# A change to a kernel

A Trainium2 kernel in Tile for eight cores. Each change is traced through the code before it is run; then its result is given, and at the end why.

## The inputs

From the reference program:

~~~python
kernel_name = 'mk_adaln_d1_jaxref_r4_3edea1'
~~~

The reference program's inputs, by name, type and shape, before any split over the cores:

~~~text
L0_attn_x: bfloat16 [8, 1024, 256]
L0_attn_Wq: bfloat16 [256, 256]
L0_attn_bq: bfloat16 [256]
L0_attn_Wk: bfloat16 [256, 256]
L0_attn_bk: bfloat16 [256]
L0_attn_Wv: bfloat16 [256, 256]
L0_attn_bv: bfloat16 [256]
L0_attn_Wp: bfloat16 [256, 256]
L0_attn_bp: bfloat16 [256]
L0_ffn_wqkv: bfloat16 [2, 256, 1536]
L0_ffn_q_scale: bfloat16 [2, 64]
L0_ffn_k_scale: bfloat16 [2, 64]
L0_ffn_wo: bfloat16 [2, 512, 256]
L0_ffn_ln_g: bfloat16 [2, 256]
L0_ffn_ln_b: bfloat16 [2, 256]
L0_ffn_w1: bfloat16 [2, 256, 1364]
L0_ffn_b1: bfloat16 [2, 1364]
L0_ffn_w2: bfloat16 [2, 682, 256]
L0_ffn_b2: bfloat16 [2, 256]
L0_c: bfloat16 [8, 256]
L0_wmod: bfloat16 [256, 1536]
~~~

## The kernel

This version passes the check below.

~~~python
import numpy as np
import ml_dtypes
import concourse.bass as bass
from concourse import mybir
from concourse.masks import make_identity
F32 = mybir.dt.float32
BF = mybir.dt.bfloat16
AF = mybir.ActivationFunctionType
OP = mybir.AluOpType
AX = mybir.AxisListType
NOSYNC = mybir.DependencyInfo(mybir.DependencyClass.NoSync, mybir.DependencyReason.DATA)
T, C, NT, NCH = 1024, 256, 8, 4
H, D = 16, 16
LH, LD = 8, 64
HID = 682
def input_shard_spec():
    ax = ("core_a", "core_b", "hbm")
    return {"L0_attn_x": (ax, None, None), "L0_c": (ax, None)}
class Eng:
    def __init__(self, eng, cost, name, per, fix):
        self.eng, self.cost, self.name, self.per, self.fix = eng, cost, name, per, fix
    def __getattr__(self, op):
        f = getattr(self.eng, op)
        def call(*a, **k):
            o = k.get("out", a[0] if a else None)
            n = 1
            for d in o.shape[1:]:
                n *= d
            if op == "tensor_reduce":
                n = 4 * n + 700
            self.cost[self.name] = self.cost.get(self.name, 0.0) + self.fix + self.per * n
            return f(*a, **k)
        return call
def _rope_tables():
    half = np.arange(0, LD, 2, dtype=np.float64)
    inv = 1.0 / 10000.0 ** (half / LD)
    t = np.arange(T, dtype=np.float64)
    fr = np.concatenate([t[:, None] * inv[None]] * 2, axis=-1)
    base = (half + 0.4 * LD) / (1.4 * LD)
    sc = base[None, :] ** ((t - T // 2) / 64.0)[:, None]
    sc = np.concatenate([sc, sc], axis=-1)
    sg = np.concatenate([-np.ones(LD // 2), np.ones(LD // 2)])[None]
    cos, sin = np.cos(fr), np.sin(fr) * sg
    tab = np.stack([cos * sc * 8.0, cos / sc, sin * sc * 8.0, sin / sc], axis=1)
    tab = tab.reshape(NT, 128, 4, LD).transpose(1, 0, 2, 3)
    return np.ascontiguousarray(tab).astype(ml_dtypes.bfloat16)
def kernel(tc, ins, outs):
    nc = tc.nc
    out = outs[0]
    I = {k[3:]: v for k, v in ins.items()}
    cost = {}
    S, SY, NG = nc.scalar, nc.sync, nc.gpsimd
    V = Eng(nc.vector, cost, "V", 0.0007, 0.09)
    G = Eng(nc.gpsimd, cost, "G", 0.0015, 0.14)
    PE = Eng(nc.tensor, cost, "P", 0.00052, 0.016)
    SA = Eng(nc.scalar, cost, "S", 0.00084, 0.07)
    def bc(ap, shape):
        return ap.to_broadcast(shape)
    with (
        tc.tile_pool(name="cst", bufs=1) as cst,
        tc.tile_pool(name="wk", bufs=2) as wk,
        tc.tile_pool(name="pp", bufs=3) as ppool,
        tc.tile_pool(name="dr", bufs=1, space=bass.MemoryType.DRAM) as drp,
        tc.tile_pool(name="ps", bufs=2, space=bass.MemoryType.PSUM) as ps,
    ):
        def ct(shape, dt, name, tag=None):
            return cst.tile(shape, dt, name=name, tag=tag or name)
        banks = {"a_done": False, "unit": None, "n": 0,
                 "of": {(0, 2): "bb", (1, 0): "ba", (1, 1): "ba", (0, 3): "bc", (1, 2): "bb", (1, 3): "bc"}}
        def bank(tag, shape, dt):
            return ps.tile(shape, dt, name=tag, tag=tag, bufs=2)
        def mmps(shape, dt=F32):
            u = banks["unit"]
            return bank(banks["of"].get(u, "ba") if banks["a_done"] else "ba", shape, dt)
        def scps(shape, dt=F32):
            banks["n"] += 1
            return bank("bb" if banks["n"] % 2 else "bc", shape, dt)
        act = {"since": [], "fence": None}
        def ACT(out_, in_, func, **kw):
            m = SA.activation(out_, in_, func, **kw)
            if func == AF.Copy:
                return m
            if act["fence"] is not None:
                tc.add_manual_dep(m.ins, act["fence"].ins.name, NOSYNC, reason="table set")
            act["since"].append(m)
            return m
        def load_exp_set():
            m = S.preload_act_table_set("natural_log_exp_and_others")
            for a in act["since"]:
                tc.add_manual_dep(m.ins, a.ins.name, NOSYNC, reason="table set")
            act["since"], act["fence"] = [], m
        load_exp_set()
        x = ct([128, NT, C], BF, "x")
        xv = I["attn_x"][0].rearrange("(t p) c -> p t c", p=128)
        RC, RQ, RK, RV = 0, 2, 4, 6
        rowa = ct([8, 128], BF, "rowa")
        wmod = [wk.tile([128, 2, 512], BF, name="wmod", tag="qk", bufs=3) for _ in range(3)]
        wmv = I["wmod"].rearrange("(k p) n -> p k n", p=128)
        wa = {}
        def load_wa(n, eng):
            wa[n] = ct([128, 2, C], BF, n)
            eng.dma_start(out=wa[n][:], in_=I["attn_" + n].rearrange("(k p) n -> p k n", p=128))
        def load_x(c):
            SY.dma_start(out=x[:, 2 * c:2 * c + 2, :], in_=xv[:, 2 * c:2 * c + 2, :])
        S.dma_start(out=rowa[0:2, :], in_=I["c"][0].rearrange("(k p) -> k p", p=128))
        load_x(0)
        for r, n in ((RQ, "bq"), (RK, "bk"), (RV, "bv")):
            S.dma_start(out=rowa[r:r + 2, :], in_=I["attn_" + n].rearrange("(k p) -> k p", p=128))
        SY.dma_start(out=wmod[0][:], in_=wmv[:, :, 0:512])
        load_wa("Wk", SY)
        load_wa("Wq", SY)
        load_x(1)
        load_wa("Wv", SY)
        for j in (1, 2):
            SY.dma_start(out=wmod[j][:], in_=wmv[:, :, j * 512:j * 512 + 512])
        load_wa("Wp", SY)
        bprow = ct([128, C], BF, "bprow")
        SY.dma_start(out=bprow[:], in_=I["attn_bp"][:].partition_broadcast(128))
        load_x(2)
        load_x(3)
        qkrow = ct([128, 2, 2, LD], BF, "qkrow")
        SY.dma_start(out=qkrow[:, :, 0, :], in_=I["ffn_q_scale"][:].partition_broadcast(128))
        SY.dma_start(out=qkrow[:, :, 1, :], in_=I["ffn_k_scale"][:].partition_broadcast(128))
        tabd = nc.inline_tensor(_rope_tables(), "rope_tab")
        tabb = ppool.tile([128, NT, 4, LD], BF, name="tabb", tag="P")
        SY.dma_start(out=tabb[:], in_=tabd[:])
        rowb = ct([32, 128], BF, "rowb")
        G.memset(rowb[:], 0.0)
        wqkv, wo, w1, w2 = [], [], [], []
        b2row = ct([128, 2, C], BF, "b2row")
        for l in range(2):
            wqkv.append(ct([128, 2, 1536], BF, f"wqkv{l}"))
            wo.append(ct([128, 4, C], BF, f"wo{l}"))
            w1.append(ct([128, 2, 12, 128], BF, f"w1{l}"))
            w2.append(ct([128, 6, C], BF, f"w2{l}"))
            tf = w1[l][:].rearrange("p k f n -> p k (f n)")
            G.memset(tf[:, :, 682:768], 0.0)
            G.memset(tf[:, :, 1450:1536], 0.0)
            G.memset(w2[l][:, 5, :], 0.0)
        def load_layer(l):
            SY.dma_start(out=wqkv[l][:], in_=I["ffn_wqkv"][l].rearrange("(k p) n -> p k n", p=128))
            SY.dma_start(out=wo[l][:], in_=I["ffn_wo"][l].rearrange("(k p) n -> p k n", p=128))
            tf = w1[l][:].rearrange("p k f n -> p k (f n)")
            w1v = I["ffn_w1"][l].rearrange("(k p) n -> p k n", p=128)
            SY.dma_start(out=tf[:, :, 0:682], in_=w1v[:, :, 0:682])
            SY.dma_start(out=tf[:, :, 768:1450], in_=w1v[:, :, 682:1364])
            SY.dma_start(out=w2[l][:, 0:5, :], in_=I["ffn_w2"][l, 0:640, :].rearrange("(k p) n -> p k n", p=128))
            SY.dma_start(out=w2[l][0:42, 5, :], in_=I["ffn_w2"][l, 640:682, :])
        load_layer(0)
        SY.dma_start(out=rowb[0:4, :], in_=I["ffn_ln_g"][:].rearrange("l (k p) -> (l k) p", p=128))
        SY.dma_start(out=rowb[4:8, :], in_=I["ffn_ln_b"][:].rearrange("l (k p) -> (l k) p", p=128))
        b1 = I["ffn_b1"]
        for l in range(2):
            for q, o in ((0, 0), (1, HID)):
                r = 8 + 12 * l + 6 * q
                SY.dma_start(out=rowb[r:r + 5, :], in_=b1[l, o:o + 640].rearrange("(k p) -> k p", p=128))
                SY.dma_start(out=rowb[r + 5:r + 6, 0:42], in_=b1[l:l + 1, o + 640:o + 682])
        SY.dma_start(out=b2row[:], in_=I["ffn_b2"][:].partition_broadcast(128))
        load_layer(1)
        def RL(l, what):
            return {"lg": 2 * l, "lb": 4 + 2 * l, "a": 8 + 12 * l, "g": 14 + 12 * l}[what]
        ident = ct([128, 128], BF, "ident")
        make_identity(nc, ident[:])
        par = ct([128, 2], F32, "par")
        pcol = ct([128, 8], F32, "pcol")
        G.memset(pcol[:], 1.0)
        G.affine_select(out=pcol[:], in_=pcol[:], pattern=[[-16, 8]], compare_op=OP.is_ge, fill=0.0, base=0, channel_multiplier=1)
        G.affine_select(out=pcol[:], in_=pcol[:], pattern=[[16, 8]], compare_op=OP.is_ge, fill=0.0, base=15, channel_multiplier=-1)
        maskd = ct([128, 128], BF, "maskd")
        G.memset(maskd[:], 0.0)
        G.affine_select(out=maskd[:], in_=maskd[:], pattern=[[1, 128]], compare_op=OP.is_ge, fill=-1e30, base=0, channel_multiplier=-1)
        mhalf = ct([128, 2], F32, "mhalf")
        V.memset(mhalf[:], -0.5)
        lnb = ct([128, 1], F32, "lnb")
        V.memset(lnb[:], float(0.5 * 16 * np.log(2.0)))
        pta = mmps([128, 8], BF)
        PE.transpose(pta[:], rowa[:], ident[0:8, 0:8])
        pca = ct([128, 8], F32, "pca")
        V.tensor_copy(pca[:], pta[:])
        sg = ct([128, 2], F32, "sg")
        ACT(sg[:], pca[:, 0:2], AF.Exp, scale=-1.0)
        V.tensor_scalar(out=sg[:], in0=sg[:], scalar1=1.0, scalar2=None, op0=OP.add)
        V.reciprocal(sg[:], sg[:])
        sf = ct([128, 2], F32, "sf")
        V.tensor_tensor(out=sf[:], in0=sg[:], in1=pca[:, 0:2], op=OP.mult)
        scol = ct([128, 4], BF, "scol")
        V.tensor_copy(scol[:, 0:2], sf[:])
        V.tensor_tensor(out=scol[:, 2:4], in0=sf[:], in1=scol[:, 0:2], op=OP.subtract)
        mc = mmps([128, 4])
        for j in range(2):
            for ft in range(2):
                for k in range(4):
                    PE.matmul(mc[:, 2 * j + ft:2 * j + ft + 1], lhsT=wmod[0][:, k % 2, j * 256 + ft * 128:j * 256 + ft * 128 + 128],
                              rhs=scol[:, k:k + 1], start=(k == 0), stop=(k == 3))
        sac = ct([128, 4], F32, "sac")
        V.tensor_copy(sac[:, 0:2], mc[:, 0:2])
        V.tensor_scalar(out=sac[:, 2:4], in0=mc[:, 2:4], scalar1=1.0, scalar2=None, op0=OP.add)
        V.tensor_reduce(out=par[:], in_=pcol[:].rearrange("p (a b) -> p b a", b=2), axis=AX.X, op=OP.add)
        bqm = ct([128, 2, 2], F32, "bqm")
        for ft in range(2):
            for p_ in range(2):
                V.tensor_tensor(out=bqm[:, ft, p_:p_ + 1], in0=pca[:, RQ + ft:RQ + ft + 1], in1=par[:, p_:p_ + 1], op=OP.mult)
        mrow = ct([128, 4, C], BF, "mrow")
        ga, sb, cb1, gb = (mrow[:, i, :] for i in range(4))
        bpg = ct([128, C], BF, "bpg")
        wpg = wa["Wp"]
        w2g = w2[1]
        pc = ct([128, 32], F32, "pc")
        tabs = [ct([128, NT, 4, LD], BF, f"tab{l}") for l in range(2)]
        def setup_rows():
            srep = wk.tile([128, 4, 128], BF, name="srep", tag="ge")
            V.tensor_copy(srep[:], bc(scol[:].unsqueeze(2), [128, 4, 128]))
            bvrep = wk.tile([128, 2, 128], BF, name="bvrep", tag="ge")
            V.tensor_copy(bvrep[:], bc(pca[:, RV:RV + 2].unsqueeze(2), [128, 2, 128]))
            bpp = mmps([128, C])
            for k in range(2):
                PE.matmul(bpp[:], lhsT=bvrep[:, k, :], rhs=wa["Wp"][:, k, :], start=(k == 0), stop=(k == 1))
            bpf = wk.tile([128, C], F32, name="bpf", tag="x2", bufs=3)
            V.tensor_tensor(out=bpf[:], in0=bpp[:], in1=bprow[:], op=OP.add)
            bpf2 = wk.tile([128, C], BF, name="bpf2", tag="bpf2", bufs=1)
            V.tensor_copy(bpf2[:], bpf[:])
            for hf in range(2):
                mr = mmps([128, 512])
                for k in range(4):
                    PE.matmul(mr[:], lhsT=srep[:, k, :], rhs=wmod[1 + hf][:, k % 2, :], start=(k == 0), stop=(k == 3))
                g0, o0 = (0, 1) if hf == 0 else (1, 0)
                gsl = mr[:, g0 * 256:g0 * 256 + 256]
                osl = mr[:, o0 * 256:o0 * 256 + 256]
                sgn = wk.tile([128, C], F32, name="sgn", tag="x2", bufs=3)
                mag = wk.tile([128, C], F32, name="mag", tag="x2", bufs=3)
                V.tensor_scalar(out=sgn[:], in0=gsl, scalar1=0.0, scalar2=2.0, op0=OP.is_ge, op1=OP.mult)
                V.tensor_scalar(out=sgn[:], in0=sgn[:], scalar1=-1.0, scalar2=None, op0=OP.add)
                V.tensor_tensor(out=mag[:], in0=gsl, in1=sgn[:], op=OP.mult)
                V.scalar_tensor_tensor(out=mrow[:, 0 if hf == 0 else 3, :], in0=mag[:], scalar=0.25, in1=sgn[:], op0=OP.max, op1=OP.mult)
                if hf == 0:
                    V.tensor_copy(mrow[:, 1, :], osl)
                    V.tensor_tensor(out=bpg[:], in0=bpf2[:], in1=ga, op=OP.mult)
                    V.tensor_tensor(out=wpg[:], in0=wa["Wp"][:], in1=bc(ga.unsqueeze(1), [128, 2, C]), op=OP.mult)
                else:
                    V.tensor_scalar(out=mrow[:, 2, :], in0=osl, scalar1=1.0, scalar2=None, op0=OP.add)
        def setup_tab(l):
            tb = tabs[l]
            for qk in range(2):
                s_ = qkrow[:, l, qk, :]
                G.tensor_tensor(out=tb[:, :, qk, :], in0=tabb[:, :, qk, :], in1=bc(s_.unsqueeze(1), [128, NT, LD]), op=OP.mult)
                for hf in range(2):
                    o, r = hf * 32, (1 - hf) * 32
                    G.tensor_tensor(out=tb[:, :, 2 + qk, o:o + 32], in0=tabb[:, :, 2 + qk, o:o + 32],
                                    in1=bc(s_[:, r:r + 32].unsqueeze(1), [128, NT, 32]), op=OP.mult)
        def setup_cols():
            pt = mmps([128, 32], BF)
            PE.transpose(pt[:], rowb[:], ident[0:32, 0:32])
            V.tensor_copy(pc[:], pt[:])
        rall = ct([128, 256], F32, "rall")
        safe = {"on": False}
        def rstd(mv, n, tag):
            r = wk.tile([128, n], F32, name=tag, tag=tag)
            V.tensor_scalar(out=r[:], in0=mv[:, :, 1], scalar1=1e-5, scalar2=None, op0=OP.add)
            G.tensor_tensor(out=r[:], in0=r[:], in1=mhalf[:, 0:n], op=OP.pow)
            return r
        def layernorm(src, dst, tag):
            mv = wk.tile([128, 2, 2], F32, name="mv", tag="mv" + tag)
            for i in range(2):
                st = wk.tile([128, 6], F32, name="st", tag="st" + tag)
                V.bn_stats(out=st[:], in_=src[i])
                V.bn_aggr(out=mv[:, i, :], in_=st[:])
            r = rstd(mv, 2, "rs" + tag)
            for i in range(2):
                V.tensor_scalar(out=dst[i], in0=src[i], scalar1=mv[:, i, 0:1], scalar2=r[:, i:i + 1], op0=OP.subtract, op1=OP.mult)
        def transpose_chunk(srcs, nk):
            p_ = mmps([128, nk, 256], BF)
            for i in range(2):
                for k in range(nk):
                    PE.transpose(p_[:, k, i * 128:(i + 1) * 128], srcs[i][:, k * 128:(k + 1) * 128], ident[:])
            return p_
        kT = ct([128, 2, T], BF, "kT")
        qM = [ct([128, 2, 4, 2, 256], BF, f"qM{b_}") for b_ in range(2)]
        for q_ in qM:
            G.memset(q_[:], 0.0)
        vA = ct([128, NT, H, D + 1], BF, "vA")
        G.memset(vA[:, :, :, D:D + 1], 1.0)
        x1 = x
        xr = x
        hx = ct([128, NT, C], BF, "hx")
        def a_pre(c):
            tk = slice(c * 256, c * 256 + 256)
            xn = wk.tile([128, 2, C], BF, name="xn", tag="xn")
            layernorm([x[:, 2 * c + i, :] for i in range(2)], [xn[:, i, :] for i in range(2)], "a")
            p_ = transpose_chunk([xn[:, i, :] for i in range(2)], 2)
            hT = wk.tile([128, 2, 256], BF, name="hT", tag="hT")
            for k in range(2):
                V.tensor_scalar(out=hT[:, k, :], in0=p_[:, k, :], scalar1=sac[:, 2 + k:3 + k], scalar2=sac[:, k:k + 1], op0=OP.mult, op1=OP.add)
            for w, isq in (("Wk", 0), ("Wq", 1)):
                pq = mmps([128, 2, 256])
                for ft in range(2):
                    for k in range(2):
                        PE.matmul(pq[:, ft, :], lhsT=wa[w][:, k, ft * 128:ft * 128 + 128], rhs=hT[:, k, :], start=(k == 0), stop=(k == 1))
                if isq:
                    qE = wk.tile([128, 2, 2, 256], BF, name="qE", tag="qE", bufs=1)
                for ft in range(2):
                    if isq:
                        for p2 in range(2):
                            V.tensor_scalar(out=qE[:, p2, ft, :], in0=pq[:, ft, :], scalar1=par[:, p2:p2 + 1], scalar2=bqm[:, ft, p2:p2 + 1], op0=OP.mult, op1=OP.add)
                    else:
                        V.tensor_scalar(out=kT[:, ft, tk], in0=pq[:, ft, :], scalar1=pca[:, RK + ft:RK + ft + 1], scalar2=None, op0=OP.add)
            for g in range(4):
                V.tensor_copy(qM[c % 2][32 * g:32 * g + 32, :, g, :, :].rearrange("p f r t -> p r f t"), qE[32 * g:32 * g + 32])
            pv = mmps([128, 2, 256])
            for i in range(2):
                for k in range(2):
                    PE.matmul(pv[:, i, :], lhsT=hT[:, k, i * 128:(i + 1) * 128], rhs=wa["Wv"][:, k, :], start=(k == 0), stop=(k == 1))
            V.tensor_copy(vA[:, 2 * c:2 * c + 2, :, 0:D], pv[:].rearrange("p i (h d) -> p i h d", d=D))
        def bank_mm(state, out_, lhsT, rhs):
            m = PE.matmul(out_, lhsT=lhsT, rhs=rhs, start=(state["first"] is None), stop=True, skip_group_check=True)
            if state["first"] is None:
                state["first"] = m
            else:
                tc.add_manual_dep(m.ins, state["first"].ins.name, NOSYNC, reason="bank start")
        def safe_weights(rows, scale, sel):
            n = len(rows)
            sf_ = ppool.tile([128, 1024], F32, name="sfs", tag="P")
            for b0 in range(0, n, 4):
                nb = min(4, n - b0)
                sp_ = mmps([128, 512])
                for b_ in range(nb):
                    PE.matmul(sp_[:, b_ * 128:b_ * 128 + 128], lhsT=rows[b0 + b_][0], rhs=rows[b0 + b_][1], start=True, stop=True)
                V.tensor_scalar(out=sf_[:, b0 * 128:(b0 + nb) * 128], in0=sp_[:, 0:nb * 128], scalar1=scale, scalar2=None, op0=OP.mult)
            for b_, kw in sel.items():
                G.affine_select(out=sf_[:, b_ * 128:b_ * 128 + 128], in_=sf_[:, b_ * 128:b_ * 128 + 128],
                                compare_op=OP.is_ge, fill=-3e38, base=0, **kw)
            mx = wk.tile([128, 1], F32, name="mxs", tag="mxs")
            V.tensor_reduce(out=mx[:], in_=sf_[:, 0:n * 128], axis=AX.X, op=OP.max)
            V.tensor_scalar(out=mx[:], in0=mx[:], scalar1=-1.0, scalar2=None, op0=OP.mult)
            pq_ = wk.tile([128, 1024], BF, name="pqs", tag="m1", bufs=3)
            ACT(pq_[:, 0:n * 128], sf_[:, 0:n * 128], AF.Exp, bias=mx[:])
            pt_ = mmps([128, 8, 128], BF)
            for b_ in range(n):
                PE.transpose(pt_[:, b_, :], pq_[:, b_ * 128:(b_ + 1) * 128], ident[:])
            pT = wk.tile([128, 8, 128], BF, name="pTs", tag="m2", bufs=2)
            V.tensor_copy(pT[:, 0:n, :], pt_[:, 0:n, :])
            return pT
        CAUSAL = dict(pattern=[[-1, 128]], channel_multiplier=1)
        WINDOW = dict(pattern=[[1, 128]], channel_multiplier=-1)
        def a_attn(c):
            oT = wk.tile([128, 2, 256], BF, name="oTA", tag="oTA")
            def pv_group(acc, st, half, par_, j, P):
                for kk in range(2):
                    kt = 2 * j + kk
                    for i in range(2):
                        if j == c and kk == 1 and i == 0:
                            continue
                        col = 256 if (j == c and kk == 1) else kk * 256 + i * 128
                        for g in range(4):
                            hl = 2 * g + par_
                            bank_mm(st, acc[:, i, hl, :], P[:, g, col:col + 128], vA[:, kt, half * 8 + hl, :])
            def finish_half(acc, half):
                rl = rall[:, (2 * c + half) * 16:(2 * c + half) * 16 + 16].rearrange("p (i h) -> p i h", i=2)
                V.reciprocal(rl, acc[:, :, :, D])
                ob = wk.tile([128, 2, 8, D], BF, name="ob", tag="ob")
                V.tensor_tensor(out=ob[:], in0=acc[:, :, :, 0:D], in1=bc(rl.unsqueeze(3), [128, 2, 8, D]), op=OP.mult)
                p_ = transpose_chunk([ob[:, i].rearrange("p h d -> p (h d)") for i in range(2)], 1)
                V.tensor_copy(oT[:, half, :], p_[:, 0, :])
            pend = None
            for half in range(2):
                acc = ps.tile([128, 2, 8, D + 1], F32, name="pva", tag="pva", bufs=1)
                st = {"first": None}
                if safe["on"]:
                    for i in range(2):
                        t = 2 * c + i
                        for hl in range(8):
                            rows = [(qM[c % 2][:, half, hl // 2, hl % 2, i * 128:i * 128 + 128], kT[:, half, kt * 128:kt * 128 + 128]) for kt in range(t + 1)]
                            pT = safe_weights(rows, 0.25, {t: CAUSAL})
                            for kt in range(t + 1):
                                bank_mm(st, acc[:, i, hl, :], pT[:, kt, :], vA[:, kt, half * 8 + hl, :])
                    finish_half(acc, half)
                    continue
                for j in range(c + 1):
                    for par_ in range(2):
                        w_ = 512 if j < c else 384
                        P = ppool.tile([128, 4, 512], BF, name="P", tag="P")
                        for g in range(4):
                            sc = scps([128, 512])
                            for kk in range(2):
                                kt = 2 * j + kk
                                q0 = 128 if (j == c and kk == 1) else 0
                                PE.matmul(sc[:, kk * 256:kk * 256 + 256 - q0], lhsT=kT[:, half, kt * 128:kt * 128 + 128],
                                          rhs=qM[c % 2][:, half, g, par_, q0:256], start=True, stop=True)
                            ACT(P[:, g, 0:w_], sc[:, 0:w_], AF.Exp, scale=0.25)
                        if j == c:
                            pd = P[:].rearrange("p g (a b) -> p g a b", b=256)[:, :, :, 0:128]
                            G.affine_select(out=pd, in_=pd, pattern=[[0, 4], [0, 2], [1, 128]],
                                            compare_op=OP.is_ge, fill=0.0, base=0, channel_multiplier=-1)
                        if pend is not None:
                            pv_group(*pend[0])
                            if pend[1]:
                                finish_half(*pend[1])
                        pend = ((acc, st, half, par_, j, P), (acc, half) if (j == c and par_ == 1) else None)
                        yield 2.0 if j == c else 2.4
            if pend is not None:
                pv_group(*pend[0])
                finish_half(*pend[1])
            G.tensor_tensor(out=xr[:, 2 * c:2 * c + 2, :], in0=x[:, 2 * c:2 * c + 2, :], in1=bc(bpg[:].unsqueeze(1), [128, 2, C]), op=OP.add)
            py = mmps([128, 2, 256])
            for i in range(2):
                for k in range(2):
                    PE.matmul(py[:, i, :], lhsT=oT[:, k, i * 128:(i + 1) * 128], rhs=wpg[:, k, :], start=(k == 0), stop=(k == 1))
            V.tensor_tensor(out=x1[:, 2 * c:2 * c + 2, :], in0=py[:], in1=xr[:, 2 * c:2 * c + 2, :], op=OP.add)
            yield 0.5
        def b_pre(c):
            layernorm([x1[:, 2 * c + i, :] for i in range(2)], [hx[:, 2 * c + i, :] for i in range(2)], "b")
            hc = hx[:, 2 * c:2 * c + 2, :]
            G.tensor_tensor(out=hc, in0=hc, in1=bc(cb1.unsqueeze(1), [128, 2, C]), op=OP.mult)
            G.tensor_tensor(out=hc, in0=hc, in1=bc(sb.unsqueeze(1), [128, 2, C]), op=OP.add)
        L = [{"out": [], "ch": []} for l in range(2)]
        qTs = [ct([128, 2, 4, 256], BF, f"qT{b_}") for b_ in range(3)]
        for q_ in qTs:
            G.memset(q_[:], 0.0)
        units = [0]
        def l_qkv(l, c, xin):
            d_, tab = L[l], tabs[l]
            p_ = transpose_chunk([xin[:, i, :] for i in range(2)], 2)
            xT = wk.tile([128, 2, 257], BF, name=f"xT{l}{c}", tag="xT", bufs=4)
            qT = qTs[units[0] % 3]
            units[0] += 1
            kT_ = wk.tile([128, 4, 256], BF, name=f"kTL{l}{c}", tag="kTL", bufs=4)
            vL = wk.tile([128, 2, LH, LD + 1], BF, name=f"vL{l}{c}", tag="vL", bufs=4)
            G.memset(vL[:, :, :, LD:LD + 1], 1.0)
            if c == 0:
                V.memset(xT[:, 1, 0:1], 0.0)
            else:
                V.tensor_copy(xT[:, 1, 0:1], d_["xc"][:])
            d_["ch"].append((xT, qT, kT_, vL))
            for k in range(2):
                V.tensor_copy(xT[:, k, k:256 + k], p_[:, k, :])
            d_["xc"] = wk.tile([128, 1], BF, name=f"xc{l}{c}", tag="xc", bufs=8)
            V.tensor_copy(d_["xc"][:], p_[:, 1, 255:256])
            yield ("set", ("xc", l, c))
            yield 1.0
            ss = wk.tile([128, 2, 16], F32, name=f"ss{l}{c}", tag="ss")
            rn = wk.tile([128, 2, 16], F32, name=f"rn{l}{c}", tag="rn")
            qks = []
            for i in range(2):
                t = 2 * c + i
                tk = slice(i * 128, i * 128 + 128)
                qk = wk.tile([128, 16, LD], BF, name=f"qk{l}{c}", tag="qk", bufs=3)
                for j in range(3):
                    pq = mmps([128, 512])
                    for k in range(2):
                        PE.matmul(pq[:], lhsT=xT[:, k, tk], rhs=wqkv[l][:, k, j * 512:j * 512 + 512], start=(k == 0), stop=(k == 1))
                    if j < 2:
                        ACT(qk[:, 8 * j:8 * j + 8, :], pq[:].rearrange("p (h d) -> p h d", d=LD), AF.Copy)
                    else:
                        if banks["a_done"]:
                            ACT(vL[:, i, :, 0:LD], pq[:].rearrange("p (h d) -> p h d", d=LD), AF.Copy)
                        else:
                            V.tensor_copy(vL[:, i, :, 0:LD], pq[:].rearrange("p (h d) -> p h d", d=LD))
                    yield 1.0
                sq = wk.tile([128, 16, LD], BF, name=f"sq{l}{c}", tag="sq", bufs=1)
                G.tensor_tensor(out=sq[:], in0=qk[:], in1=qk[:], op=OP.mult)
                m1 = wk.tile([128, 2, 8, LD], BF, name=f"m1{l}{c}", tag="m1", bufs=3)
                m2 = wk.tile([128, 2, 8, 2, 32], BF, name=f"m2{l}{c}", tag="m2", bufs=2)
                qv = qk[:].rearrange("p (a h) d -> p a h d", a=2)
                V.tensor_tensor(out=m1[:], in0=qv, in1=bc(tab[:, t, 0:2, :].unsqueeze(2), [128, 2, 8, LD]), op=OP.mult)
                for hf in range(2):
                    o, r = hf * 32, (1 - hf) * 32
                    V.tensor_tensor(out=m2[:, :, :, hf, :], in0=qv[:, :, :, r:r + 32],
                                    in1=bc(tab[:, t, 2:4, o:o + 32].unsqueeze(2), [128, 2, 8, 32]), op=OP.mult)
                V.tensor_tensor(out=m1[:], in0=m1[:], in1=m2[:].rearrange("p a h x d -> p a h (x d)"), op=OP.add)
                V.tensor_reduce(out=ss[:, i, :], in_=sq[:], axis=AX.X, op=OP.add)
                qks.append(m1)
                yield 3.0
            V.tensor_scalar(out=ss[:], in0=ss[:], scalar1=1e-24, scalar2=2e14, op0=OP.max, op1=OP.min)
            ACT(ss[:], ss[:], AF.Ln, scale=65536.0)
            ACT(rn[:], ss[:], AF.Exp, scale=-0.5, bias=lnb[:])
            yield 1.5
            for i in range(2):
                tk = slice(i * 128, i * 128 + 128)
                m1 = qks[i]
                (G if i == 0 else V).tensor_tensor(out=m1[:], in0=m1[:], in1=bc(rn[:, i, :].rearrange("p (a h) -> p a h", a=2).unsqueeze(3), [128, 2, 8, LD]), op=OP.mult)
                yield 1.0
                p2 = mmps([128, 8, 128], BF)
                mf = m1[:].rearrange("p a h d -> p (a h d)")
                for j in range(8):
                    PE.transpose(p2[:, j, :], mf[:, j * 128:(j + 1) * 128], ident[:])
                for s_ in range(2):
                    V.tensor_copy(qT[64 * s_:64 * s_ + 64, s_, :, tk], p2[64 * s_:64 * s_ + 64, 0:4, :])
                ACT(kT_[:, :, tk], p2[:, 4:8, :], AF.Copy)
                yield 1.0
            yield ("set", ("kv", l, c))
        def l_attn(l, c, xin):
            d_ = L[l]
            if c:
                yield ("need", ("kv", l, c - 1))
                yield ("need", ("oc", l, c - 1))
            xT, qT = d_["ch"][c][0:2]
            oT = wk.tile([128, 4, 257], BF, name=f"oTL{l}{c}", tag="oTL", bufs=2)
            if c == 0:
                V.memset(oT[:, :, 0:1], 0.0)
            else:
                V.tensor_copy(oT[:, :, 0:1], d_["oc"][:])
            Ph = []
            lo = 128 if c == 0 else 0
            blks = ([] if c == 0 else [(2 * c - 1, 0, 0, 1)]) + [(2 * c, 128, 0, 2), (2 * c + 1, 384, 1, 1)]
            for hg in range(0 if safe["on"] else 2):
                P = wk.tile([128, 4, 512], BF, name=f"PL{l}{c}", tag="PL", bufs=3)
                Ph.append(P)
                for sp in range(2):
                    hp = 2 * hg + sp
                    scs = [mmps([128, 512]) for _ in range(2)]
                    sts = [{"first": None} for _ in range(2)]
                    for s_ in range(2):
                        bank_mm(sts[s_], scs[s_][:].rearrange("p (a b) -> p a b", b=128)[:, 1:4:2, :], ident[:], bc(maskd[:].unsqueeze(1), [128, 2, 128]))
                    for kt, col, q0, nq in blks:
                        for s_ in range(2):
                            bank_mm(sts[s_], scs[s_][:, col:col + nq * 128], d_["ch"][kt // 2][2][:, hp, (kt % 2) * 128:(kt % 2) * 128 + 128],
                                    qT[:, s_, hp, q0 * 128:(q0 + nq) * 128])
                    for s_ in range(2):
                        ACT(P[:, 2 * sp + s_, lo:512], scs[s_][:, lo:512], AF.Exp)
                    yield 1.5
                pm = P[:].rearrange("p h (a b) -> p h a b", b=256)[:, :, (1 if c == 0 else 0):2, 0:128]
                G.affine_select(out=pm, in_=pm, pattern=[[0, 4], [0, 1 if c == 0 else 2], [-1, 128]],
                                compare_op=OP.is_ge, fill=0.0, base=0, channel_multiplier=1)
                yield 0.5
            obs = []
            for i in range(2):
                t = 2 * c + i
                ob = wk.tile([128, LH, LD], BF, name=f"obL{l}{c}", tag="obL")
                for hh in range(2):
                    pt_ = "pva" if banks["a_done"] and (l, c) in ((0, 2), (0, 3), (1, 3)) else "pvl"
                    acc = ps.tile([128, 4, LD + 1], F32, name=f"{pt_}{l}{c}", tag=pt_, bufs=1)
                    st = {"first": None}
                    for h4 in range(4):
                        h = hh * 4 + h4
                        if safe["on"]:
                            kts = [t - 1, t] if t else [t]
                            rows = [(qT[:, h % 2, h // 2, i * 128:i * 128 + 128], d_["ch"][kt // 2][2][:, h // 2, (kt % 2) * 128:(kt % 2) * 128 + 128]) for kt in kts]
                            pT = safe_weights(rows, 1.0, {len(kts) - 1: CAUSAL, **({0: WINDOW} if t else {})})
                            for n_, kt in enumerate(kts):
                                bank_mm(st, acc[:, h4, :], pT[:, n_, :], d_["ch"][kt // 2][3][:, kt % 2, h, :])
                            continue
                        for kk in range(2):
                            kt = t - 1 + kk
                            if kt < 0:
                                continue
                            col = i * 256 + kk * 128
                            bank_mm(st, acc[:, h4, :], Ph[hh][:, h4, col:col + 128], d_["ch"][kt // 2][3][:, kt % 2, h, :])
                    r0 = 128 + 64 * l + 16 * c + 8 * i + 4 * hh
                    rl = rall[:, r0:r0 + 4]
                    V.reciprocal(rl, acc[:, :, LD])
                    V.tensor_tensor(out=ob[:, hh * 4:hh * 4 + 4, :], in0=acc[:, :, 0:LD], in1=bc(rl.unsqueeze(2), [128, 4, LD]), op=OP.mult)
                    yield 1.2
                obs.append(ob[:].rearrange("p h d -> p (h d)"))
            yield ("set", ("pv", l, c))
            if (l, c) == (1, NCH - 1) and not safe["on"]:
                send_flag()
            p_ = transpose_chunk(obs, 4)
            V.tensor_copy(oT[:, :, 1:257], p_[:])
            d_["oc"] = wk.tile([128, 4, 1], BF, name=f"oc{l}{c}", tag="oc", bufs=8)
            V.tensor_copy(d_["oc"][:], p_[:, :, 255:256])
            yield ("set", ("oc", l, c))
            yield 1.5
            x2 = wk.tile([128, 2, 384], BF, name=f"x2{l}{c}", tag="x2", bufs=3)
            for i in range(2):
                py = mmps([128, 384])
                for k in range(4):
                    PE.matmul(py[:, 0:256], lhsT=oT[:, k, 1 + i * 128:129 + i * 128], rhs=wo[l][:, k, :], start=(k == 0), stop=(k == 3))
                PE.matmul(py[:, 256:384], lhsT=xT[:, 1, i * 128:i * 128 + 128], rhs=ident[:], start=True, stop=False)
                for k in range(4):
                    PE.matmul(py[:, 256:384], lhsT=oT[:, k, i * 128:i * 128 + 128], rhs=wo[l][:, k, 128:256], start=False, stop=(k == 3))
                V.tensor_tensor(out=x2[:, i, 0:256], in0=py[:, 0:256], in1=xin[:, i, :], op=OP.add)
                ACT(x2[:, i, 256:384], py[:, 256:384], AF.Copy)
            d_["x2", c] = x2
            yield 2.0
        def l_ffn(l, c):
            d_ = L[l]
            x2 = d_["x2", c]
            hn = wk.tile([128, 2, C], BF, name=f"hn{l}{c}", tag="hn")
            src = [x2[:, i, :].rearrange("p (a b) -> p a b", b=128)[:, 0:3:2, :] for i in range(2)]
            layernorm(src, [hn[:, i, :].rearrange("p (a b) -> p a b", b=128) for i in range(2)], "f")
            x2r_t = wk.tile([128, 2, C], BF, name=f"x2r{l}{c}", tag="x2r")
            x2r = x2r_t[:]
            G.tensor_tensor(out=x2r, in0=x2[:, :, 0:256], in1=bc(b2row[:, l, :].unsqueeze(1), [128, 2, C]), op=OP.add)
            if l == 1:
                G.tensor_tensor(out=x2r, in0=x2r, in1=bc(gb.unsqueeze(1), [128, 2, C]), op=OP.mult)
                G.tensor_tensor(out=x2r, in0=x2r, in1=x1[:, 2 * c:2 * c + 2, :], op=OP.add)
            yield 2.5
            p_ = transpose_chunk([hn[:, i, :] for i in range(2)], 2)
            h2 = wk.tile([128, 2, 256], BF, name=f"h2{l}{c}", tag="h2")
            for k in range(2):
                V.tensor_scalar(out=h2[:, k, :], in0=p_[:, k, :], scalar1=pc[:, RL(l, "lg") + k:RL(l, "lg") + k + 1],
                                scalar2=pc[:, RL(l, "lb") + k:RL(l, "lb") + k + 1], op0=OP.mult, op1=OP.add)
            yield 1.0
            hid = ge = wk.tile([128, 6, 256], BF, name=f"ge{l}{c}", tag="ge", bufs=2)
            last = None
            prev = act["since"]
            fence = act["fence"]
            gs = []
            for f2 in range(3):
                pg = mmps([128, 2, 256])
                for f in range(2):
                    for k in range(2):
                        PE.matmul(pg[:, f, :], lhsT=w1[l][:, k, 6 + 2 * f2 + f, :], rhs=h2[:, k, :], start=(k == 0), stop=(k == 1))
                for f in range(2):
                    gcol = RL(l, "g") + 2 * f2 + f
                    m = SA.activation(ge[:, 2 * f2 + f, :], pg[:, f, :], AF.Gelu, bias=pc[:, gcol:gcol + 1])
                    if not gs:
                        for a in prev + ([fence] if fence else []):
                            tc.add_manual_dep(m.ins, a.ins.name, NOSYNC, reason="table set")
                    else:
                        tc.add_manual_dep(m.ins, gs[0].ins.name, NOSYNC, reason="table set")
                    gs.append(m)
            act["since"] = gs
            load_exp_set()
            cost["S"] += 2.6
            yield 3.0
            for f2 in range(3):
                pa = mmps([128, 2, 256])
                for f in range(2):
                    for k in range(2):
                        PE.matmul(pa[:, f, :], lhsT=w1[l][:, k, 2 * f2 + f, :], rhs=h2[:, k, :], start=(k == 0), stop=(k == 1))
                for f in range(2):
                    acol = RL(l, "a") + 2 * f2 + f
                    V.scalar_tensor_tensor(out=hid[:, 2 * f2 + f, :], in0=pa[:, f, :], scalar=pc[:, acol:acol + 1], in1=ge[:, 2 * f2 + f, :], op0=OP.add, op1=OP.mult)
                yield 0.8
            py = mmps([128, 2, 256])
            ww = w2[0] if l == 0 else w2g
            for i in range(2):
                for k in range(6):
                    PE.matmul(py[:, i, :], lhsT=hid[:, k, i * 128:(i + 1) * 128], rhs=ww[:, k, :], start=(k == 0), stop=(k == 5))
            o_ = hx[:, 2 * c:2 * c + 2, :] if l == 0 else ct([128, 2, C], BF, f"piece{c}")[:]
            V.tensor_tensor(out=o_, in0=py[:], in1=x2r, op=OP.add)
            d_["out"].append(o_)
            yield 3.0
        ev, order = {}, []
        def stream_a():
            a_pre(0)
            setup_rows()
            a_pre(1)
            setup_tab(0)
            setup_cols()
            for c in range(NCH):
                if c == 1:
                    G.tensor_tensor(out=w2g[:], in0=w2[1][:], in1=bc(gb.unsqueeze(1), [128, 6, C]), op=OP.mult)
                    setup_tab(1)
                yield from a_attn(c)
                b_pre(c)
                yield 3.0
                yield ("set", ("x", 0, c))
                if c + 2 < NCH:
                    a_pre(c + 2)
                    yield 0.5
            banks["a_done"] = True
        def stream_l(l, c, piece_done):
            yield ("need", ("x", l, c))
            if c:
                yield ("need", ("xc", l, c - 1))
            xin = hx[:, 2 * c:2 * c + 2, :] if l == 0 else L[0]["out"][c]
            n = len(order)
            order.append((l, c))
            if n >= 3:
                yield ("need", ("pv",) + order[n - 3])
            yield from l_qkv(l, c, xin)
            yield from l_attn(l, c, xin)
            yield from l_ffn(l, c)
            if l == 0:
                yield ("set", ("x", 1, c))
            else:
                piece_done(c)
        units_of = [None] + [(l, c) for c in range(NCH) for l in range(2)]
        def drive(tasks, bonus):
            q = [[0.0, i, g, None] for i, g in enumerate(tasks)]
            free = {}
            while q:
                run = [t for t in q if t[3] is None or t[3] in ev]
                for t in run:
                    if t[3] is not None:
                        t[0], t[3] = max(t[0], ev[t[3]]), None
                t = min(run, key=lambda t: (t[0] - bonus[t[1]], t[1]))
                cost.clear()
                banks["unit"] = units_of[t[1]]
                try:
                    r = next(t[2])
                except StopIteration:
                    q.remove(t)
                    continue
                if isinstance(r, tuple) and r[0] == "need":
                    t[3] = r[1]
                    continue
                end = t[0] + (0.0 if t[1] == 0 else sum(cost.values()) + 0.2 * len(cost))
                for e, c_ in cost.items():
                    free[e] = max(free.get(e, 0.0), t[0]) + c_
                    end = max(end, free[e])
                t[0] = end
                if isinstance(r, tuple):
                    ev[r[1]] = t[0]
        def reset_act():
            act["since"], act["fence"] = [], None
            load_exp_set()
        evs = [drp.tile([8, 128, 2 * C], BF, name=f"every{c}") for c in range(NCH - 1)] + [ct([128, 8, 2 * C], BF, "every")]
        evf = ct([128, 8, 16], BF, "evf")
        badc = ct([1, 1], mybir.dt.int32, "badc")
        def store(c, ev_, sb):
            for r in range(8):
                SY.dma_start(out=out[r].rearrange("(t p) c -> p t c", p=128)[:, 2 * c:2 * c + 2, :],
                             in_=(ev_[:, r, :] if sb else ev_[r]).rearrange("p (t c) -> p t c", c=C))
        with tc.collective(replica_groups=[list(range(8))], shared_outs=[e[:] for e in evs] + [evf[:]], sems=NCH + 1) as cc:
            def send_flag():
                f1 = ct([128, 256], F32, "f1")
                V.tensor_scalar(out=f1[:], in0=rall[:], scalar1=1e-37, scalar2=None, op0=OP.is_ge)
                V.scalar_tensor_tensor(out=f1[:], in0=rall[:], scalar=1e30, in1=f1[:], op0=OP.is_le, op1=OP.mult)
                f2 = ct([128, 1], F32, "f2")
                V.tensor_reduce(out=f2[:], in_=f1[:], axis=AX.X, op=OP.min)
                f3 = ct([128, 16], BF, "f3")
                V.tensor_scalar(out=f3[:], in0=bc(f2[:], [128, 16]), scalar1=-1.0, scalar2=1.0, op0=OP.mult, op1=OP.add)
                inc = cc.remote_dma_broadcast_einops(evf[:], f3[:], remote_sem=cc.sems[NCH], repeat="R p f -> S p R f")
                cc.wait_inc(cc.sems[NCH], inc, acquire=[evf[:]])
                ones = ct([128, 1], BF, "ones")
                G.memset(ones[:], 1.0)
                fp = mmps([1, 128])
                PE.matmul(fp[:], lhsT=ones[:], rhs=evf[:].rearrange("p r f -> p (r f)"), start=True, stop=True)
                bad = ct([1, 1], F32, "bad")
                V.tensor_reduce(out=bad[:], in_=fp[:], axis=AX.X, op=OP.max)
                V.tensor_copy(badc[:], bad[:])
            def piece_done(c):
                inc = cc.remote_dma_broadcast_einops(evs[c][:], L[1]["out"][c].rearrange("p t c -> p (t c)"), remote_sem=cc.sems[c],
                                                     repeat="R p f -> S R p f" if c < NCH - 1 else "R p f -> S p R f")
                cc.wait_inc(cc.sems[c], inc, acquire=[evs[c][:]])
                store(c, evs[c], c == NCH - 1)
            drive([stream_a()] + [stream_l(l, c, piece_done) for c in range(NCH) for l in range(2)],
                  [0.0] + [0.0 for c in range(NCH) for l in range(2)])
        again = nc.values_load(badc[0:1, 0:1], min_val=0, max_val=1024)
        with tc.If(again != 0):
            safe["on"] = True
            banks["a_done"] = False
            reset_act()
            for d_ in L:
                d_["out"], d_["ch"] = [], []
            for c in range(NCH):
                SY.dma_start(out=x[:, 2 * c:2 * c + 2, :], in_=xv[:, 2 * c:2 * c + 2, :])
            for c in range(NCH):
                a_pre(c)
                for _ in a_attn(c):
                    pass
                b_pre(c)
            for l in range(2):
                for c in range(NCH):
                    xin = hx[:, 2 * c:2 * c + 2, :] if l == 0 else L[0]["out"][c]
                    for g in (l_qkv(l, c, xin), l_attn(l, c, xin), l_ffn(l, c)):
                        for _ in g:
                            pass
            evr = [drp.tile([8, 128, 2 * C], BF, name=f"again{c}") for c in range(NCH)]
            with tc.collective(replica_groups=[list(range(8))], shared_outs=[e[:] for e in evr], sems=NCH) as c2:
                for c in range(NCH):
                    inc = c2.remote_dma_broadcast_einops(evr[c][:], L[1]["out"][c].rearrange("p t c -> p (t c)"), remote_sem=c2.sems[c], repeat="R p f -> S R p f")
                    c2.wait_inc(c2.sems[c], inc, acquire=[evr[c][:]])
                    store(c, evr[c], False)
~~~

## The check

Each version is built for the chip and then run in the instruction-level simulator with its race detector on. The run must end, and the outputs must be finite and agree with the reference within bounds. A version can fail by a data race, a semaphore race, a deadlock, NaN or inf, wrong values, a read of memory that it has not written, or a refusal by the build. The simulator fills memory that was never written with NaN and refuses most reads of bytes that still belong to an earlier tile. Tile gives a tile its slot at its first write; tiles of one tag take their slots in the order in which the code first writes them, while other ready work may be reordered; a deadlock over slots is found when the kernel is built.

## Change 1, to the kernel above

~~~diff
--- before.py
+++ after.py
@@ -78,7 +78,7 @@
         act = {"since": [], "fence": None}
         def ACT(out_, in_, func, **kw):
             m = SA.activation(out_, in_, func, **kw)
-            if func == AF.Copy:
+            if func in (AF.Copy, AF.Square):
                 return m
             if act["fence"] is not None:
                 tc.add_manual_dep(m.ins, act["fence"].ins.name, NOSYNC, reason="table set")
@@ -94,7 +94,7 @@
         xv = I["attn_x"][0].rearrange("(t p) c -> p t c", p=128)
         RC, RQ, RK, RV = 0, 2, 4, 6
         rowa = ct([8, 128], BF, "rowa")
-        wmod = [wk.tile([128, 2, 512], BF, name="wmod", tag="qk", bufs=3) for _ in range(3)]
+        wmod = [wk.tile([128, 2, 512], BF, name="wmod", tag="qk", bufs=5) for _ in range(3)]
         wmv = I["wmod"].rearrange("(k p) n -> p k n", p=128)
         wa = {}
         def load_wa(n, eng):
@@ -169,6 +169,8 @@
         maskd = ct([128, 128], BF, "maskd")
         G.memset(maskd[:], 0.0)
         G.affine_select(out=maskd[:], in_=maskd[:], pattern=[[1, 128]], compare_op=OP.is_ge, fill=-1e30, base=0, channel_multiplier=-1)
+        epst = ct([128, 1], F32, "epst")
+        V.memset(epst[:], 1e-5)
         mhalf = ct([128, 2], F32, "mhalf")
         V.memset(mhalf[:], -0.5)
         lnb = ct([128, 1], F32, "lnb")
@@ -255,6 +257,10 @@
         safe = {"on": False}
         def rstd(mv, n, tag):
             r = wk.tile([128, n], F32, name=tag, tag=tag)
+            if tag == "rsa":
+                ACT(r[:], mv[:, :, 1], AF.Ln, bias=epst[:])
+                ACT(r[:], r[:], AF.Exp, scale=-0.5)
+                return r
             V.tensor_scalar(out=r[:], in0=mv[:, :, 1], scalar1=1e-5, scalar2=None, op0=OP.add)
             G.tensor_tensor(out=r[:], in0=r[:], in1=mhalf[:, 0:n], op=OP.pow)
             return r
@@ -276,7 +282,7 @@
         kT = ct([128, 2, T], BF, "kT")
         qM = [ct([128, 2, 4, 2, 256], BF, f"qM{b_}") for b_ in range(2)]
         for q_ in qM:
-            G.memset(q_[:], 0.0)
+            V.memset(q_[:], 0.0)
         vA = ct([128, NT, H, D + 1], BF, "vA")
         G.memset(vA[:, :, :, D:D + 1], 1.0)
         x1 = x
@@ -331,7 +337,7 @@
             mx = wk.tile([128, 1], F32, name="mxs", tag="mxs")
             V.tensor_reduce(out=mx[:], in_=sf_[:, 0:n * 128], axis=AX.X, op=OP.max)
             V.tensor_scalar(out=mx[:], in0=mx[:], scalar1=-1.0, scalar2=None, op0=OP.mult)
-            pq_ = wk.tile([128, 1024], BF, name="pqs", tag="m1", bufs=3)
+            pq_ = wk.tile([128, 1024], BF, name="pqs", tag="qk", bufs=5)
             ACT(pq_[:, 0:n * 128], sf_[:, 0:n * 128], AF.Exp, bias=mx[:])
             pt_ = mmps([128, 8, 128], BF)
             for b_ in range(n):
@@ -442,32 +448,35 @@
             for i in range(2):
                 t = 2 * c + i
                 tk = slice(i * 128, i * 128 + 128)
-                qk = wk.tile([128, 16, LD], BF, name=f"qk{l}{c}", tag="qk", bufs=3)
+                qk = wk.tile([128, 16, LD], BF, name=f"qk{l}{c}", tag="qk", bufs=5)
+                sq = wk.tile([128, 16, LD], BF, name=f"sq{l}{c}", tag="sq", bufs=2)
+                late = banks["a_done"]
                 for j in range(3):
                     pq = mmps([128, 512])
                     for k in range(2):
                         PE.matmul(pq[:], lhsT=xT[:, k, tk], rhs=wqkv[l][:, k, j * 512:j * 512 + 512], start=(k == 0), stop=(k == 1))
+                    pqv = pq[:].rearrange("p (h d) -> p h d", d=LD)
                     if j < 2:
-                        ACT(qk[:, 8 * j:8 * j + 8, :], pq[:].rearrange("p (h d) -> p h d", d=LD), AF.Copy)
+                        ACT(qk[:, 8 * j:8 * j + 8, :], pqv, AF.Copy)
+                        if late:
+                            ACT(sq[:, 8 * j:8 * j + 8, :], pqv, AF.Square)
+                    elif late:
+                        ACT(vL[:, i, :, 0:LD], pqv, AF.Copy)
                     else:
-                        if banks["a_done"]:
-                            ACT(vL[:, i, :, 0:LD], pq[:].rearrange("p (h d) -> p h d", d=LD), AF.Copy)
-                        else:
-                            V.tensor_copy(vL[:, i, :, 0:LD], pq[:].rearrange("p (h d) -> p h d", d=LD))
+                        V.tensor_copy(vL[:, i, :, 0:LD], pqv)
                     yield 1.0
-                sq = wk.tile([128, 16, LD], BF, name=f"sq{l}{c}", tag="sq", bufs=1)
-                G.tensor_tensor(out=sq[:], in0=qk[:], in1=qk[:], op=OP.mult)
-                m1 = wk.tile([128, 2, 8, LD], BF, name=f"m1{l}{c}", tag="m1", bufs=3)
+                if not late:
+                    G.tensor_tensor(out=sq[:], in0=qk[:], in1=qk[:], op=OP.mult)
                 m2 = wk.tile([128, 2, 8, 2, 32], BF, name=f"m2{l}{c}", tag="m2", bufs=2)
                 qv = qk[:].rearrange("p (a h) d -> p a h d", a=2)
-                V.tensor_tensor(out=m1[:], in0=qv, in1=bc(tab[:, t, 0:2, :].unsqueeze(2), [128, 2, 8, LD]), op=OP.mult)
                 for hf in range(2):
                     o, r = hf * 32, (1 - hf) * 32
                     V.tensor_tensor(out=m2[:, :, :, hf, :], in0=qv[:, :, :, r:r + 32],
                                     in1=bc(tab[:, t, 2:4, o:o + 32].unsqueeze(2), [128, 2, 8, 32]), op=OP.mult)
-                V.tensor_tensor(out=m1[:], in0=m1[:], in1=m2[:].rearrange("p a h x d -> p a h (x d)"), op=OP.add)
                 V.tensor_reduce(out=ss[:, i, :], in_=sq[:], axis=AX.X, op=OP.add)
-                qks.append(m1)
+                V.tensor_tensor(out=qv, in0=qv, in1=bc(tab[:, t, 0:2, :].unsqueeze(2), [128, 2, 8, LD]), op=OP.mult)
+                V.tensor_tensor(out=qv, in0=qv, in1=m2[:].rearrange("p a h x d -> p a h (x d)"), op=OP.add)
+                qks.append(qv)
                 yield 3.0
             V.tensor_scalar(out=ss[:], in0=ss[:], scalar1=1e-24, scalar2=2e14, op0=OP.max, op1=OP.min)
             ACT(ss[:], ss[:], AF.Ln, scale=65536.0)
@@ -476,10 +485,10 @@
             for i in range(2):
                 tk = slice(i * 128, i * 128 + 128)
                 m1 = qks[i]
-                (G if i == 0 else V).tensor_tensor(out=m1[:], in0=m1[:], in1=bc(rn[:, i, :].rearrange("p (a h) -> p a h", a=2).unsqueeze(3), [128, 2, 8, LD]), op=OP.mult)
+                (G if i == 0 else V).tensor_tensor(out=m1, in0=m1, in1=bc(rn[:, i, :].rearrange("p (a h) -> p a h", a=2).unsqueeze(3), [128, 2, 8, LD]), op=OP.mult)
                 yield 1.0
                 p2 = mmps([128, 8, 128], BF)
-                mf = m1[:].rearrange("p a h d -> p (a h d)")
+                mf = m1.rearrange("p a h d -> p (a h d)")
                 for j in range(8):
                     PE.transpose(p2[:, j, :], mf[:, j * 128:(j + 1) * 128], ident[:])
                 for s_ in range(2):
@@ -679,7 +688,8 @@
                 cost.clear()
                 banks["unit"] = units_of[t[1]]
                 try:
-                    r = next(t[2])
+                    with tc.high_priority(offset=400 if banks["a_done"] and banks["unit"] in ((0, 2), (0, 3), (1, 3)) else 0):
+                        r = next(t[2])
                 except StopIteration:
                     q.remove(t)
                     continue
~~~

### Trace

1. The hunks in order.
 - `ACT` returns early for `AF.Square` as well as `AF.Copy`, so Square gets no table-set edges.
 - `wmod` moves to `bufs=5` on tag "qk".
 - `epst` [128,1] F32 is new.
 - `rstd` gets an Ln/Exp path for "rsa".
 - The `qM` memsets move to VectorE.
 - `pqs` moves from tag "m1" to "qk".
 - In `l_qkv`, `sq` has two slots and may be written by Square from PSUM; the rope product is done in place in `qk`; tag "m1" disappears.
 - The second loop uses `m1` as an access pattern.
 - `drive` wraps `next` in `tc.high_priority`.

2. Space. A "qk" tile is 16*64*2 = 2048 bytes, the same as `wmod` (2*512*2) and `pqs` (1024*2).
 - Changes: "qk" goes 3 to 5, +4096; "m1" goes 3 to 0, -6144; "sq" goes 1 to 2, +2048. Net 0.
 - `epst` adds 4 bytes, 32 if padded to that.
 - Constants in bytes: x 4096, rowa 256, wa 4096, bprow and qkrow 1024, rowb 256, b2row 1024, wqkv 12288, wo 4096, w1 12288, w2 6144, ident and maskd 512, mrow 2048, bpg 512, pc 128, tabs 8192, rall 1024, kT 4096, qM 16384, vA 4352, hx 4096, qTs 12288, every 8192, evf 256, f1 1024, pieces 4096, small ones near 550. That is about 113300.
 - Work pool: qk 10240, ge 6144, x2 4608, bpf2 512, xn, hT and qE 6144, m2 4096, oTA 2048, ob 1024, xT about 4200, kTL 8192, vL 8320, sq 4096, PL 12288, obL 2048, oTL about 4160, hn, x2r and h2 6144, ss and rn 512, small ones near 1150. That is about 85900.
 - "P" is 3*4096 = 12288. The sum is about 211500 against about 208 KiB. The margin is thin, but growth is only `epst`, so the space holds by these counts.

3. Tag consistency. Do all users of "qk" agree? `wmod`, `pqs` and `qk` all say `bufs=5`. `sq` has one call with `bufs=2`. No user of "m1" is left.

4. The Ln/Exp path. `layernorm(..., "a")` calls `rstd(mv, 2, "rs" + tag)`, so the tag is "rsa". Ln reads `mv[:, :, 1]`, [128,2] with step 2, with bias `epst[:]`, written by `V.memset(epst[:], 1e-5)` before `drive` starts. Then exp(-0.5*ln(var+1e-5)) is the same quantity as pow(var+1e-5, -0.5). A per-partition pointer bias is legal on ScalarE. Both functions lie in `natural_log_exp_and_others`, which `load_exp_set()` names. The Trainium skill's activation page gives 165 ulp for exp, far below bf16 rounding of `xn`. Values hold.

5. Table order of that path. Could Ln run while the Gelu set is active? Both calls go through `ACT`, take an edge from `act["fence"]` and join `since`; the next Gelu takes edges from all of `prev`. These edges point back in code order. `a_pre` has no yield inside, so its tiles do not straddle another task. In the repeat branch `reset_act()` loads the set first. Closed.

6. Square without a fence. It may fall while the Gelu set is active. The Trainium skill lists relu, copy, identity and abs as filler in every set, and puts square only in the 1-ulp class. It also says a back-end pass places a load before any activation that needs one. The printed code does not show whether Square is in both sets; a small risk stays open.

7. Square's operands. `pqv` is the PSUM bank [128,8,64] in F32, and the output is bf16 in SBUF. Copy and Square read it on the same engine, so no second engine touches the bank then. j=0 writes `sq[:, 0:8]`, j=1 writes `sq[:, 8:16]`, and the reduce reads all 16. With `late` false, GpSimd writes all of `sq` from `qk`. `late` is fixed once per i, so exactly one writer covers the tile.

8. In-place rope. For i=0, `m2` is formed from `qv` halves first; then `qv *= tab[0:2]`, then `qv += m2`. The old code computed m1 = qv*tab and m1 += m2, with the same factors. The GpSimd read of `qk` for `sq` precedes the overwrite in code, so Tile orders it. Input and output patterns are identical, so the partial-overlap warning for 2-port modes does not apply. `qks` holds `qv`, and `m1.rearrange("p a h d -> p (a h d)")` merges a contiguous [16,64] row of 1024. Values agree.

9. Slots of "qk". `qk` now lives until the transposes of the second loop. Could a cycle form? The gate `("pv",) + order[n - 3]` admits three units, so six `qk` tiles can in principle compete for five slots. The sixth would be unit C's i=1, waiting on unit A's i=0 release, with A's transposes not yet traced; C's `pq` would then hold banks that A's `p2` might want. That needs C to reach i=1 before A finishes its second loop. Layer 1 of a chunk waits for `("set", ("x", 1, c))` after that chunk's whole FFN, and layer 0 of the next waits for `a_attn`. `drive` always advances the earliest task, so three such aligned units look unlikely. The old "m1" with three slots already had two units competing for four tiles, a tighter count. Not closed by a line, but not followed to a failure.

10. Slots of "sq". A late tile is held across j=0..2. Two units take A0, B0, A1 (after A0's reduce, already traced) and B1. Trouble needs a third unit's `sq`, plus a shared bank tag. After `a_done` the pairs are "bb" (0,2),(1,2), "bc" (0,3),(1,3) and "ba" (1,0),(1,1). In the first two the second unit starts after the first's FFN. For "ba", (1,1) trails (1,0) through its `xc` need. Unlikely.

11. `safe_weights`. `pqs` takes "qk" in order and is finished by the transposes in the same call. In the repeat branch the generators run one after another. At the start `wmod` takes three of five slots and is freed after `setup_rows`.

12. `tc.high_priority`. `next` can raise StopIteration through the `with`. A contextlib-style manager re-raises it, and the outer `except` catches it; the manager's own code is not printed. Offset 400 reorders only ready work, and tags keep code order. (1,3)'s `send_flag` and `piece_done` may come earlier, but each uses its own `cc.sems[...]`, and the program is the same on all cores.

13. `qM` on VectorE: bf16 memset to SBUF, legal, and before `a_pre` writes it.

14. Weighing. No certain fault was found. The riskiest new access is the in-place `V.tensor_tensor(out=qv, in0=qv, ...)` after the `sq` and `m2` reads; the code order of those lines under Tile's dependencies closes it. What remains is a slot cycle over "qk" and "sq" with the new priority, then space. The forecast is a pass.

Verdict before the run: it passes the check (chance of passing: 77 in 100).

### Result

The version passed the check.

## Why change 1 passed

A near version read memory that it had not written, or went out of bounds:

~~~text
concourse.bass_interp.WorkerFailure: Worker process crashed during simulation: 1 (exit code 1), 2 (exit code 1), 3 (exit code 1), 4 (exit code 1), 5 (exit code 1), 6 (exit code 1), 7 (exit code 1), 8 (exit code 1)
Worker 1 raised RuntimeError: Attempt to read data for sbuf tensor sq11_2799 (id: 252) accessed memory that's potentially conflicting with
- sq02_2037 (line 452, id: 206)
(The other workers' errors are in this exception's `raised
~~~

From that version to this one:

~~~diff
--- before.py
+++ after.py
@@ -451,4 +451,5 @@
                 qk = wk.tile([128, 16, LD], BF, name=f"qk{l}{c}", tag="qk", bufs=5)
                 sq = wk.tile([128, 16, LD], BF, name=f"sq{l}{c}", tag="sq", bufs=2)
+                late = banks["a_done"]
                 for j in range(3):
                     pq = mmps([128, 512])
@@ -458,12 +459,12 @@
                     if j < 2:
                         ACT(qk[:, 8 * j:8 * j + 8, :], pqv, AF.Copy)
-                        if banks["a_done"]:
+                        if late:
                             ACT(sq[:, 8 * j:8 * j + 8, :], pqv, AF.Square)
-                    elif banks["a_done"]:
+                    elif late:
                         ACT(vL[:, i, :, 0:LD], pqv, AF.Copy)
                     else:
                         V.tensor_copy(vL[:, i, :, 0:LD], pqv)
                     yield 1.0
-                if not banks["a_done"]:
+                if not late:
                     G.tensor_tensor(out=sq[:], in0=qk[:], in1=qk[:], op=OP.mult)
                 m2 = wk.tile([128, 2, 8, 2, 32], BF, name=f"m2{l}{c}", tag="m2", bufs=2)
~~~

The place where this could most easily break is the choice of who writes `sq`. In `l_qkv` the tile has two candidate writers: `AF.Square` from PSUM inside the `j` loop, or `G.tensor_tensor(out=sq[:], in0=qk[:], ...)` after it. Each `j` trip ends in `yield 1.0`, and `stream_a` may run `banks["a_done"] = True` during any of those yields.

`late = banks["a_done"]`, taken once per `i` before the loop, binds all the tests to one value. Then either both halves come from Square or GpSimd writes all 16 heads, and the reduce `in_=sq[:]` finds every byte written.

The near version tested `banks["a_done"]` afresh each time. If the flag turned true after j=0 (or after j=1) and before the last test, Square skipped at least the first half and the GpSimd multiply was skipped too. In the near version's run the reduce read bytes that the tile never wrote, still belonging to the slot's earlier tile. The message says this: a read of `sq11` meets `sq02`. The message does not name the trip at which the flag turned; that part is likely.

The rule, that most reads of bytes still owned by an earlier tile are refused, comes from the check's text and the message.

The trace in hindsight. Step 7 decided it: "`late` is fixed once per i, so exactly one writer covers the tile" is the line that closes the risk, though it did not spell out the flag turning during a yield.

Step 2's total rests on rounded sums.

Guesses: step 6 left Square's table membership open, step 9 was "not closed by a line", step 10 ended on "Unlikely", and step 12 rested on the unprinted manager. The build and run settle the slot cycles, the space and the StopIteration path for this schedule. They do not settle on the chip whether Square stands in the Gelu set; there the skill page's back-end load pass is the support.

To carry over. When a generator picks a tile's writer by a flag that another task may set between its yields, check that all the tests that pick the writer of the same bytes use one saved value.
